# A change to a kernel

A Trainium2 kernel in raw Bass. Each change is traced through the code before it is run; then its result is given, and at the end why.

## The inputs

From the reference program:

~~~python
kernel_name = 'mk_adj_preln_d2_adj_r2_20bb8a'
~~~

The reference program's inputs, by name, type and shape:

~~~text
x: float32 [8, 1024, 128]
adj: float32 [1024, 1024]
L0_gnn_Ws: float32 [3, 128, 128]
L0_gnn_bias: float32 [128]
L1_gnn_weight_1: float32 [128, 128, 7]
~~~

## The kernel

This version passes the check below. Parts that the changes do not touch are left out, as marked.

~~~python
from contextlib import ExitStack
import concourse.bass as bass
from concourse import mybir
F32 = mybir.dt.float32
F16 = mybir.dt.float16
BF16 = mybir.dt.bfloat16
I32 = mybir.dt.int32
ALU = mybir.AluOpType
ACT = mybir.ActivationFunctionType
AX = mybir.AxisListType
ABSMAX = bass.bass_isa.ReduceOp.absmax
P = 128
EXPONENT = 0x7F800000
TINY = 2.0 ** -100
PART = 2.0 ** 14
H_SCALE = 2.0 ** 11
EPS = 1e-5
def build(nc, x, adj_t, w0, bias, w1, out):
    T2, _, HC = x.shape
    M = T2 // 2
    N = M * P
    F = bias.shape[0]
    HB = HC // F
    NB = [3, 4]
    DIAG = N + P
    J1 = 2 * M
    LOADS = M // 2
    BOUND = PART / (F * 2)
    adj_pairs = adj_t.rearrange("(i k p) m -> i p k m", p=P, k=2)
    x_pairs = x.rearrange("(i k) p n -> i p k n", k=2)
    with ExitStack() as ctx:
        def sb(name, shape, dt=F32):
            return ctx.enter_context(nc.sbuf_tensor(name, shape, dt))
        def sem(name):
            return ctx.enter_context(nc.semaphore(name))
        G = sb("G", [P, 3, 2 * M, HC])
        work = sb("work", [P, 4 * N])
        stage = [work[:, h * 2 * N:(h + 1) * 2 * N].rearrange("p (k m) -> p k m", k=2) for h in range(2)]
# ... lines 39 to 42 left out
        ATh_all = sb("ATh", [P, M * DIAG], F16)
        ATl_all = sb("ATl", [P, M * DIAG], F16)
        ATh, ATl = (t[:, 0:M * N].rearrange("p (k m) -> p k m", k=M) for t in (ATh_all, ATl_all))
        ATh_diag, ATl_diag = (t[:, :].rearrange("p (k m) -> p k m", m=DIAG)[:, :, 0:P]
                              for t in (ATh_all, ATl_all))
        ADh = sb("ADh", [P, M, P], F16)
        ADl = sb("ADl", [P, M, P], F16)
# ... lines 50 to 52 left out
        w0_in = sb("w0_in", [P, 3, F])
# ... lines 54 to 58 left out
        offdiag = sb("offdiag", [P, P], F16)
        bias_b = sb("bias_b", [P, F])
        deg_sb = Zl[1][0:1, 0:2 * N // HC, :].rearrange("p m n -> p (m n)").bitcast(F32)
# ... lines 62 to 69 left out
        asum = [sb(f"asum{h}", [P, 2]) for h in range(2)]
        ascale = [sb(f"ascale{h}", [P, 2]) for h in range(2)]
# ... lines 72 to 92 left out
        pw = sb("pw", [P, 16, 6])
        psA = ctx.enter_context(nc.psum_tensor("psA", [P, 2, 512], F32))
        psT = ctx.enter_context(nc.psum_tensor("psT", [P, 2, 512], F32))
        psW = ctx.enter_context(nc.psum_tensor("psW", [P, HB, 512], F32))
        deg_row = [psA[0:1, v, :] for v in range(2)]
# ... lines 98 to 105 left out
        S = {n: sem(n) for n in names}
# ... lines 107 to 112 left out
        def tile(j, t):
            return G[:, j, t, :]
        def by_batch(ap):
            return ap.rearrange("p (b f) -> p b f", f=F)
        def two_batches(ap, e):
            return by_batch(ap)[:, 2 * e:2 * e + 2, :]
        TARGET = [1, 0, 2, 1, 0]
        SOURCE = {0: 2, 2: 1, 3: 1, 6: 2, 7: 2, 8: 1, 9: 1}
        SPLIT_NO = {0: 0, 2: 1, 3: 2, 6: 3, 7: 4, 8: 5, 9: 6}
        block = ctx.enter_context(nc.Block())
        @block.sync
        def _(sp):
            sp.dma_start(w0_in[:, :, :], w0.rearrange("k i o -> i k o")).then_inc(w_in0, 16)
            def load_x(i):
                if i >= 2:
                    sp.wait_ge(x_in[i % 2], 16 * (i // 2))
                sp.dma_start(G[:, 0, 2 * i:2 * i + 2, :], x_pairs[i]).then_inc(x_in[i % 2], 16)
            def load_adj(i):
                if i >= 2:
                    sp.wait_ge(at_lo, 2 * (i - 1))
                sp.dma_start(stage[i % 2], adj_pairs[i]).then_inc(adj_in[i % 2], 16)
            load_x(0)
            load_adj(0)
            sp.dma_start(bias_b[:, :], bias.partition_broadcast(P)).then_inc(bias_in, 16)
            load_x(1)
            load_adj(1)
            load_x(2)
            for i in range(2, LOADS):
                load_x(i + 1)
                load_adj(i)
            for i in range(LOADS + 1, 2 * LOADS):
                load_x(i)
            sp.dma_start(w1_in[:, :, :], w1.rearrange("k i o -> i k o")).then_inc(w_in1, 16)
            with sp.Fori(0, 2 * M) as t:
                sp.wait_ge(bank_free, t + 8 * M + 3)
                sp.dma_start(out[t], tile(0, t)).then_inc(out_done, 16)
            sp.wait_ge(out_done, 16 * 2 * M)
        @block.gpsimd
        def _(pool):
            nc.gpsimd.memset(ident[:, :], 0.0).then_inc(consts, 1)
            nc.gpsimd.memset(offdiag[:, :], 1.0).then_inc(consts, 1)
            nc.gpsimd.memset(one[:, :], 1.0).then_inc(consts, 1)
            pool.wait_ge(consts, 3)
            for t, v in ((ident, 1.0), (offdiag, 0.0)):
                nc.gpsimd.affine_select(out=t[:, :], in_=t[:, :], compare_op=ALU.not_equal, fill=v, base=0,
                                        pattern=[[-1, P]], channel_multiplier=1).then_inc(consts, 1)
            pool.wait_ge(w_max, 1)
            nc.gpsimd.partition_all_reduce(wgmax[:, 0:1], wmax[:, 0:1], P, ABSMAX).then_inc(w_gmax, 1)
            pool.wait_ge(consts, 5)
            pool.wait_ge(bias_in, 16)
            def add_bias(t):
                pool.wait_ge(xn_done, t + 1)
                pool.nop(nofuse=True)
                nc.gpsimd.tensor_tensor(by_batch(tile(0, t)), by_batch(tile(0, t)),
                                        bias_b[:, :].unsqueeze(1).broadcast_to([P, HB, F]), ALU.add).then_inc(bias_added, 1)
            with pool.Fori(0, LOADS) as i:
                add_bias(2 * i)
                add_bias(2 * i + 1)
                for v in range(2):
                    k = 2 * i + v
                    for at, ad, ready in ((ATh_diag, ADh, at_hi), (ATl_diag, ADl, at_lo)):
                        pool.wait_ge(ready, k + 1)
                        nc.gpsimd.tensor_copy(ad[:, k, :], at[:, k, :]).then_inc(ad_copied, 1)
                    pool.wait_ge(ad_copied, 2 * k + 2)
                    pool.nop(nofuse=True)
                    for at in (ATh_diag, ATl_diag):
                        last = nc.gpsimd.tensor_tensor(at[:, k, :], at[:, k, :], offdiag[:, :], ALU.mult)
                    last.then_inc(at_masked, 1)
            for v in range(2):
                add_bias(M + v)
            pool.wait_ge(f_max, 1)
            for i in range(2):
                nc.gpsimd.partition_all_reduce(fgmax[:, i:i + 1], fmax[:, i:i + 1], P, ABSMAX).then_inc(f_gmax, 1)
            with pool.Fori(M + 2, 2 * M) as t:
                add_bias(t)
            pool.wait_ge(w_max, 2)
            nc.gpsimd.partition_all_reduce(wgmax[:, 1:2], wmax[:, 1:2], P, ABSMAX).then_inc(w_gmax, 1)
            for n, q in enumerate(q for q in SPLIT_NO if q):
                pool.wait_ge(half_max, n + 1)
                c = q % 2
                nc.gpsimd.partition_all_reduce(hgmax[:, c:c + 1], hmax[:, c:c + 1], P, ABSMAX).then_inc(half_gmax, 1)
        @block.scalar
        def _(act):
            def deviation(call, v):
                act.wait_ge(ln_var, call + 1)
                nc.scalar.activation(sd[:, v, :], var[:, v, :], ACT.Sqrt).then_inc(ln_sd, 1)
            def normalise(tiles):
                for t, u in tiles:
                    for b in range(HB):
                        last = nc.scalar.activation(xn[u][:, b * F:(b + 1) * F], tile(0, t)[:, b * F:(b + 1) * F],
                                                    ACT.Identity, scale=rstd[:, u, b:b + 1], bias=shift[:, u, b:b + 1])
                    last.then_inc(xn_done, 1)
            def transposed_hi(j, u):
                act.wait_ge(xT_done, j + 1)
                nc.scalar.activation(hTh[u][:, :], psT[:, u, :], ACT.Relu).then_inc(hT_hi, 1)
            def columns(j, t, layer, z=None, m=None, halves=(0, 1)):
                k = NB[layer] - 1
                addends = slice(F, (k if z is not None else k + 1) * F)
                for e in halves:
                    act.wait_ge(hw_done, 2 * j + e + 1)
                    if z is not None:
                        nc.scalar.activation(two_batches(Zh[z][:, m, :], e), psW[:, 2 * e:2 * e + 2, k * F:(k + 1) * F],
                                             ACT.Copy, scale=zw[:, layer, bass.ds(m, 1)])
                    ps = psW[:, 2 * e:2 * e + 2, addends].rearrange("p b (k f) -> p k b f", f=F)
                    to = G[:, 1:1 + ps.shape[1], t, 2 * e * F:2 * (e + 1) * F].rearrange("p k (b f) -> p k b f", f=F)
                    nc.scalar.activation(to, ps, ACT.Copy, scale=wback[:, layer:layer + 1]).then_inc(cols_done, 1)
            def weights_hi(layer):
                act.wait_ge(w_scale, layer + 1)
                nc.scalar.activation(Wh[layer][:, :], wcat[layer][:, 0:NB[layer], :].rearrange("p k o -> p (k o)"),
                                     ACT.Copy, scale=wscale[:, layer:layer + 1]).then_inc(w_hi, 1)
            def split_hi_tile(q, m):
                c = q % 2
                scale = zscale0[:, :] if q == 0 else zscale[:, c, :]
                nc.scalar.activation(Zh[q % 3][:, m, :], tile(SOURCE[q], m + c * M), ACT.Copy,
                                     scale=scale[:, bass.ds(m, 1)]).then_inc(z_hi, 1)
            def split_hi(q):
                act.wait_ge(scale_ready, SPLIT_NO[q] + 1)
                if q == 0:
                    for m in range(M):
                        split_hi_tile(q, m)
                else:
                    with act.Fori(0, M) as m:
                        split_hi_tile(q, m)
            def column_sums(r):
                act.wait_ge(adj_in[r % 2], 16 * (r // 2 + 1))
                for v in range(2):
                    last = nc.scalar.activation(junk[v], stage[r % 2][:, v, :], ACT.Abs, accum_out=asum[r % 2][:, v:v + 1])
                last.then_inc(a_sum, 1)
            def adjacency_hi(r):
                act.wait_ge(a_scale, r + 1)
                for v in range(2):
                    nc.scalar.activation(ATh[:, 2 * r + v, :], stage[r % 2][:, v, :], ACT.Copy,
                                         scale=ascale[r % 2][:, v:v + 1]).then_inc(at_hi, 1)
            deviation(0, slice(0, 2))
            column_sums(0)
            act.wait_ge(ln_shift, 1)
            normalise([(0, 0)])
            weights_hi(0)
            normalise([(1, 1)])
            deviation(1, slice(0, 2))
            for r in range(2 * LOADS + 1):
                def finish(v):
                    if r:
                        z, m = (1, 2 * (r - 1) + v - M) if r > LOADS else (None, None)
                        columns(2 * (r - 1) + v, 2 * (r - 1) + v, 0, z, m)
                def transposed(v):
                    if r < 2 * LOADS:
                        transposed_hi(2 * r + v, v)
                def normalise_next(v):
                    if r < 2 * LOADS - 1:
                        if v == 0:
                            act.wait_ge(ln_shift, r + 2)
                        normalise([(2 * (r + 1) + v, v)])
                finish(0)
                transposed(0)
                if r == 0:
                    transposed(1)
                    adjacency_hi(0)
                normalise_next(0)
                if r == LOADS:
                    act.wait_ge(degrees, LOADS)
                    nc.scalar.copy(deg_sb[0:1, 512:2 * 512], deg_row[1]).then_inc(deg_copied, 1)
                finish(1)
                if r:
                    transposed(1)
                if r == LOADS:
                    act.wait_ge(dinv_step, 1)
                    nc.scalar.activation(root[:, :], root_in[:, :], ACT.Sqrt).then_inc(dinv_step, 1)
                normalise_next(1)
                if r < 2 * LOADS - 2:
                    deviation(r + 2, slice(0, 2))
                if 0 < r < LOADS:
                    adjacency_hi(r)
                if r < LOADS - 1:
                    column_sums(r + 1)
                if r == LOADS:
                    split_hi(0)
                    act.wait_ge(f_scaled, 1)
            weights_hi(1)
            split_hi(2)
            def follow(c, m, u, last=False):
                j = m - 1 + J1 + c * M
                finished = (j, m - 1 + c * M, 1, (4 + c) % 3, m - 1)
                transposed_hi(j, 1 - u)
                deviation(j + 1 - J1 + 2 * LOADS, u)
                columns(*finished, halves=(0,))
                act.wait_ge(ln_shift, j + 1 - J1 + 2 * LOADS + 1)
                normalise([(m + c * M, u)])
                if c == 1 and last:
# ... lines 302 to 328 left out
                split_hi(q)
        @block.tensor
        def _(pe):
            def products(q, m, bank, ks, arriving=False, first=0, final=M - 1):
                zh, zl = Zh[q % 3], Zl[q % 3]
                for k in ks:
                    if arriving:
                        pe.wait_ge(z_lo, k + 1)
                    for a, z in ((ATh, zh), (ATh, zl), (ATl, zh)):
                        last = nc.tensor.matmul(psA[:, bank, :], a[:, k, bass.ts(m, P)], z[:, k, :],
                                                start=(k == first and z is zh and a is ATh),
                                                stop=(k == final and a is ATl))
                if ks[-1] == final:
                    last.then_inc(mm_done, 1)
            def chain_transpose(j, u):
                pe.wait_ge(xn_done, j + 1)
                pe.wait_ge(hT_lo, j + 1)
                for b in range(HB):
                    last = nc.tensor.transpose(psT[:, u, b * F:(b + 1) * F], xn[u][:, b * F:(b + 1) * F], ident[:, :])
                last.then_inc(xT_done, 1)
            def chain_weights(j, u, layer, halves=(0, 1)):
                pe.wait_ge(hT_hi, j + 1)
                n = NB[layer] * F
                for e in halves:
                    pe.wait_ge(psW_free, 2 * j + e + 1)
                    for b in (2 * e, 2 * e + 1):
                        for w in (Wh, Wl):
                            nc.tensor.matmul(psW[:, b, 0:n], hTh[u][:, b * F:(b + 1) * F], w[layer][:, :],
                                             start=(w is Wh), stop=False)
                    pe.wait_ge(hT_lo, j + 3)
                    for b in (2 * e, 2 * e + 1):
                        last = nc.tensor.matmul(psW[:, b, 0:n], hTl[u][:, b * F:(b + 1) * F], Wh[layer][:, :],
                                                start=False, stop=True)
                    last.then_inc(hw_done, 1)
            def slot(q, m, bank):
                pe.wait_ge(bank_free, m + q * M + 1)
                products(q, m, bank, range(M))
            def slot_with_chain(q, m, bank, j, u, last_tile=None):
                pe.wait_ge(bank_free, m + q * M + 1)
                products(q, m, bank, range(M - 2))
                chain_transpose(j, u)
                products(q, m, bank, range(M - 2, M - 1))
                if last_tile is not None:
                    pe.wait_ge(z_lo, last_tile)
                products(q, m, bank, range(M - 1, M))
                chain_weights(j, u, 1)
            pe.wait_ge(consts, 5)
            def pair_transpose(r):
                for v in range(2):
                    chain_transpose(2 * r + v, v)
            def pair_degrees(r):
                for k in (2 * r, 2 * r + 1):
                    pe.wait_ge(at_masked, k + 1)
                    for a in (ATh, ATl):
                        for n in range(2):
                            last = nc.tensor.matmul(deg_row[n], abackb[:, k:k + 1], a[:, k, n * 512:(n + 1) * 512],
                                                    start=(k == 0 and a is ATh), stop=(k == M - 1 and a is ATl))
                last.then_inc(degrees, 1)
            for r in range(LOADS):
                pair_transpose(r)
                if r:
                    chain_weights(2 * r - 1, 1, 0)
                else:
                    pe.wait_ge(w_lo, 1)
                chain_weights(2 * r, 0, 0)
                if r:
                    pair_degrees(r - 1)
            pair_transpose(LOADS)
            chain_weights(M - 1, 1, 0, halves=(0,))
            pair_degrees(LOADS - 1)
            chain_weights(M - 1, 1, 0, halves=(1,))
            pe.wait_ge(deg_copied, 2)
            for m in range(M):
                last = nc.tensor.matmul(deg_ps[:, m:m + 1], deg_sb[0:1, m * P:(m + 1) * P], one[0:1, :], start=True, stop=True)
            last.then_inc(deg_ready, 1)
            chain_weights(M, 0, 0)
            pair_transpose(LOADS + 1)
            pe.wait_ge(deg_read, 3)
            pe.wait_ge(bank_free, 1)
            products(0, 0, 0, range(M), arriving=True)
            for s in range(1, LOADS + 1):
                r = LOADS + s
                if 1 < s < LOADS:
                    pair_transpose(r)
                pe.wait_ge(bank_free, s + 1)
                products(0, s, s % 2, range(M // 2))
                chain_weights(2 * r - 1, 1, 0)
                products(0, s, s % 2, range(M // 2, M))
                if s < LOADS:
                    chain_weights(2 * r, 0, 0)
            for m in range(LOADS + 1, M):
                slot(0, m, m % 2)
            pe.wait_ge(zc_lo, 2 * M)
            with pe.Fori(0, LOADS) as i:
                for u in range(2):
                    slot(1, 2 * i + u, u)
            pe.wait_ge(w_lo, 2)
            for c in range(2):
                q = 2 + c
                z_all = M * (SPLIT_NO[q] + 1)
                if c == 0:
                    pe.wait_ge(z_lo, z_all)
                    slot(q, 0, 0)
                    slot(q, 1, 1)
                    chain_transpose(J1, 0)
                    pe.wait_ge(bank_free, 2 + q * M + 1)
                    products(q, 2, 0, range(2))
                    chain_weights(J1, 0, 1)
# ... lines 437 to 440 left out
                else:
                    pe.wait_ge(z_lo, z_all - 1)
                    slot_with_chain(q, 0, 0, J1 + M - 1, 1, last_tile=z_all)
                    slot_with_chain(q, 1, 1, J1 + M, 0)
# ... lines 445 to 447 left out
                        m = 2 * i + (1 if u else 2)
                        slot_with_chain(q, m, u, m - 1 + J1 + c * M, 1 - u)
                slot_with_chain(q, M - 1, 1, M - 2 + J1 + c * M, 0)
            pe.wait_ge(zc_lo, 4 * M)
            pe.wait_ge(bank_free, 4 * M + 1)
            products(4, 0, 0, range(1, M - 1), first=1, final=0)
            chain_transpose(J1 + 2 * M - 1, 1)
# ... lines 455 to 462 left out
            slot(4, M - 1, 1)
            for q in range(5, 10):
                if q == 5:
                    pe.wait_ge(zc_lo, 6 * M)
                else:
                    pe.wait_ge(z_lo, M * (SPLIT_NO[q] + 1))
                with pe.Fori(0, LOADS) as i:
                    for u in range(2):
                        slot(q, 2 * i + u, u)
        @block.vector
        def _(dve):
            def powers(src, n, w, call):
                t = pw[:, n, :]
                nc.vector.tensor_scalar(t[:, 0:w], src, TINY, None, ALU.max).then_inc(pow2_step, 1)
                dve.wait_ge(pow2_step, 3 * call + 1)
                nc.vector.tensor_scalar(t[:, 2:2 + w].bitcast(I32), t[:, 0:w].bitcast(I32), EXPONENT, None,
                                        ALU.bitwise_and).then_inc(pow2_step, 1)
                dve.wait_ge(pow2_step, 3 * call + 2)
                nc.vector.reciprocal(t[:, 4:4 + w], t[:, 2:2 + w]).then_inc(pow2_step, 1)
                dve.wait_ge(pow2_step, 3 * call + 3)
                return t[:, 2:2 + w], t[:, 4:4 + w]
            CALL = {"w0": 0, "f0": 1 + LOADS, "w1": 2 + LOADS, 2: 3 + LOADS, "f1": 4 + LOADS,
                    3: 5 + LOADS, 6: 6 + LOADS, 7: 7 + LOADS, 8: 8 + LOADS, 9: 9 + LOADS}
            SLOT_OF_PW = {k: n for n, k in enumerate(["a0", "a1", *CALL])}
            def weights_cat(layer):
                return wcat[layer][:, 0:NB[layer], :].rearrange("p k o -> p (k o)")
            def weights_maximum(layer):
                dve.wait_ge(w_combined, 2 * layer + 1)
                if layer == 0:
                    dve.wait_ge(w_combined, 2)
                nc.vector.tensor_reduce(wmax[:, layer:layer + 1], weights_cat(layer), AX.X, ALU.max,
                                        apply_absolute_value=True).then_inc(w_max, 1)
            def weights_scale(layer):
                dve.wait_ge(w_gmax, layer + 1)
                p, rp = powers(wgmax[:, layer:layer + 1], SLOT_OF_PW[f"w{layer}"], 1, CALL[f"w{layer}"])
                nc.vector.tensor_scalar(wback[:, layer:layer + 1], p, 1.0 / (PART * H_SCALE), None, ALU.mult)
                nc.vector.tensor_scalar(wscale[:, layer:layer + 1], rp, PART, None, ALU.mult).then_inc(w_scale, 1)
            def weights_lo(layer):
                dve.wait_ge(w_scale, layer + 1)
                dve.wait_ge(w_hi, layer + 1)
                nc.vector.scalar_tensor_tensor(Wl[layer][:, :], weights_cat(layer), wscale[:, layer:layer + 1],
                                               Wh[layer][:, :], ALU.mult, ALU.subtract).then_inc(w_lo, 1)
# ... lines 505 to 518 left out
            def factors(call, v):
                dve.wait_ge(ln_sd, call + 1)
                nc.vector.reciprocal(r0[:, v, :], sd[:, v, :]).then_inc(ln_r0, 1)
                dve.wait_ge(ln_r0, call + 1)
                nc.vector.tensor_tensor(nt[:, v, :], r0[:, v, :], var[:, v, :], ALU.mult).then_inc(ln_n1, 1)
                dve.wait_ge(ln_n1, call + 1)
                nc.vector.scalar_tensor_tensor(nt2[:, v, :], nt[:, v, :], -0.5 * H_SCALE, r0[:, v, :],
                                               ALU.mult, ALU.mult).then_inc(ln_n2, 1)
                dve.wait_ge(ln_n2, call + 1)
                nc.vector.scalar_tensor_tensor(rstd[:, v, :], nt2[:, v, :], 1.5 * H_SCALE, r0[:, v, :],
                                               ALU.add, ALU.mult).then_inc(ln_rstd, 1)
                dve.wait_ge(ln_rstd, call + 1)
                nc.vector.scalar_tensor_tensor(shift[:, v, :], moments[:, v, :, 0], -1.0, rstd[:, v, :],
                                               ALU.mult, ALU.mult).then_inc(ln_shift, 1)
            def transposed_lo(j, u):
                dve.wait_ge(hT_hi, j + 1)
                nc.vector.scalar_tensor_tensor(hTl[u][:, :], psT[:, u, :], 0.0, hTh[u][:, :],
                                               ALU.max, ALU.subtract).then_inc(hT_lo, 1)
# ... lines 537 to 550 left out
            def evacuate(q, m, bank):
                p, c = q // 2, q % 2
                g = m + q * M
                t = tile(TARGET[p], m + c * M)
                back = alpha0[:, p // 2, :] if p in (0, 2) else alpha[:, c, :]
                dve.wait_ge(mm_done, g + 1)
                nc.vector.scalar_tensor_tensor(t, psA[:, bank, :], back[:, bass.ds(m, 1)], t,
                                               ALU.mult, ALU.add).then_inc(bank_free, 1)
                if p in (0, 2, 3):
                    dve.wait_ge(bank_free, g + 3)
                    nc.vector.tensor_reduce(tmax[:, c, bass.ds(m, 1)], t, AX.X, ALU.max,
                                            apply_absolute_value=True).then_inc(row_max, 1)
# ... lines 563 to 569 left out
            def half_scale(q):
# ... lines 571 to 573 left out
                nc.vector.tensor_scalar(zscale[:, c, :], frow[:, layer, :], rp, PART, ALU.mult,
                                        ALU.mult).then_inc(scale_ready, 1)
                nc.vector.tensor_scalar(zback[:, c:c + 1], pq, 1.0 / PART, None, ALU.mult).then_inc(hm_step, 1)
                dve.wait_ge(hm_step, 2 * n)
                nc.vector.tensor_scalar(alpha[:, c, :], avec[:, layer, :], zback[:, c:c + 1], None, ALU.mult)
                dve.wait_ge(scale_ready, n + 1)
            def split_lo_tile(q, m):
                c = q % 2
                scale = zscale0[:, :] if q == 0 else zscale[:, c, :]
                dve.wait_ge(z_hi, m + M * SPLIT_NO[q] + 1)
                nc.vector.scalar_tensor_tensor(Zl[q % 3][:, m, :], tile(SOURCE[q], m + c * M),
                                               scale[:, bass.ds(m, 1)], Zh[q % 3][:, m, :],
                                               ALU.mult, ALU.subtract).then_inc(z_lo, 1)
            def split_lo(q, first, n):
                if q == 0:
                    for m in range(first, first + n):
                        split_lo_tile(q, m)
                else:
                    with dve.Fori(first, first + n) as m:
                        split_lo_tile(q, m)
            def layer_scale(layer):
                dve.wait_ge(f_gmax, layer + 1)
                wp = pw[:, SLOT_OF_PW[f"w{layer}"], :]
                pf, rpf = powers(fgmax[:, layer:layer + 1], SLOT_OF_PW[f"f{layer}"], 1, CALL[f"f{layer}"])
                f = fb[:, 2 * layer:2 * layer + 1]
                b = fb[:, 2 * layer + 1:2 * layer + 2]
                nc.vector.tensor_scalar(f, rpf, wp[:, 4:5], BOUND, ALU.mult, ALU.mult).then_inc(f_step, 1)
                nc.vector.tensor_scalar(b, pf, wp[:, 2:3], 1.0 / BOUND, ALU.mult, ALU.mult).then_inc(f_step, 1)
                dve.wait_ge(f_step, 2 * layer + 2)
                if layer == 0:
                    nc.vector.tensor_scalar(zscale0[:, :], frow[:, 0, :], f, None, ALU.mult).then_inc(scale_ready, 1)
                nc.vector.tensor_scalar(zw[:, layer, :], frow[:, layer, :], f, wback[:, layer:layer + 1],
                                        ALU.mult, ALU.mult).then_inc(f_scaled, 1)
                nc.vector.tensor_scalar(alpha0[:, layer, :], avec[:, layer, :], b, None, ALU.mult).then_inc(f_scaled, 1)
                dve.wait_ge(f_scaled, 2 * layer + 2)
            nc.vector.memset(avec[:, 1, :], 1.0).then_inc(bank_free, 2)
            nc.vector.memset(tmax[:, :, :], 0.0).then_inc(hT_lo, 2)
            nc.vector.memset(pw[:, 0, :], 0.0).then_inc(psW_free, 2)
            dve.wait_ge(w_in0, 16)
            nc.vector.tensor_tensor(w0_in[:, 0, :], w0_in[:, 0, :], w0_in[:, 2, :], ALU.subtract).then_inc(w_combined, 1)
            nc.vector.tensor_scalar(w0_in[:, 2, :], w0_in[:, 2, :], 2.0, None, ALU.mult).then_inc(w_combined, 1)
            def degree_factors():
                dve.wait_ge(deg_ready, 1)
                nc.vector.tensor_scalar(positive[:, :], deg_ps, 0.0, None, ALU.is_gt).then_inc(deg_read, 1)
                nc.vector.tensor_scalar(root_in[:, :], deg_ps, 0.0, None, ALU.is_le).then_inc(deg_read, 1)
                dve.wait_ge(deg_read, 2)
                nc.vector.tensor_tensor(deg[:, :], positive[:, :], deg_ps, ALU.mult).then_inc(deg_read, 1)
# ... lines 621 to 641 left out
                nc.vector.tensor_scalar(avec[:, 0, :], dinv[:, :], -1.0, None, ALU.mult)
            def pair_statistics(r):
                dve.wait_ge(x_in[r % 2], 16 * (r // 2 + 1))
                statistics(r, [(2 * r, 0), (2 * r + 1, 1)], slice(0, 2))
            def column_scales(r):
                h = r % 2
                dve.wait_ge(a_sum, r + 1)
                p, rp = powers(asum[h][:, :], h, 2, r + 1)
                nc.vector.tensor_scalar(ascale[h][:, :], rp, PART, None, ALU.mult).then_inc(a_scale, 1)
                nc.vector.tensor_scalar(aback[:, 2 * r:2 * r + 2], p, 1.0 / PART, None, ALU.mult)
                nc.vector.tensor_scalar(abackb[:, 2 * r:2 * r + 2], p, 1.0 / PART, None, ALU.mult)
            pair_statistics(0)
            weights_maximum(0)
            factors(0, slice(0, 2))
            weights_scale(0)
            column_scales(0)
            pair_statistics(1)
            weights_lo(0)
            for r in range(2 * LOADS + 1):
                def finish(v):
                    if r:
                        z, m = (1, 2 * (r - 1) + v - M) if r > LOADS else (None, None)
                        first_columns(2 * (r - 1) + v, 2 * (r - 1) + v, 0, z, m)
                def transposed(v):
                    if r < 2 * LOADS:
                        transposed_lo(2 * r + v, v)
                def next_factors(n):
                    if n < 2 * LOADS:
                        dve.wait_ge(xn_done, 2 * n)
                        factors(n, slice(0, 2))
                if r == 0:
                    next_factors(1)
                finish(0)
                transposed(0)
                if r > LOADS:
                    evacuate(0, r - LOADS - 1, (r - LOADS - 1) % 2)
                if r < 2 * LOADS - 2:
                    pair_statistics(r + 2)
                if r == LOADS:
                    dve.wait_ge(degrees, LOADS)
                    nc.vector.tensor_copy(deg_sb[0:1, 0:512], deg_row[0]).then_inc(deg_copied, 1)
                finish(1)
                transposed(1)
                if r == LOADS:
                    degree_factors()
                if r < LOADS:
                    for v in range(2):
                        k = 2 * r + v
                        dve.wait_ge(at_hi, k + 1)
                        nc.vector.scalar_tensor_tensor(ATl[:, k, :], stage[r % 2][:, v, :], ascale[r % 2][:, v:v + 1],
                                                       ATh[:, k, :], ALU.mult, ALU.subtract).then_inc(at_lo, 1)
                        if v == 0:
                            next_factors(r + 2)
                if r < LOADS - 1:
                    column_scales(r + 1)
                if r == LOADS:
                    layer_scale(0)
                    split_lo(0, 0, M)
                if r >= LOADS:
                    next_factors(r + 2)
            dve.wait_ge(w_in1, 16)
            nc.vector.tensor_tensor(w1_in[:, 1:4, :], w1_in[:, 1:4, :], w1_in[:, 4:7, :], ALU.add).then_inc(w_combined, 1)
            weights_maximum(1)
            weights_scale(1)
            weights_lo(1)
            for m in range(LOADS, M):
                evacuate(0, m, m % 2)
            half_maximum(2)
            evacuate(1, 0, 0)
# ... lines 711 to 771 left out
_INS = ["x", "adj", "L0_gnn_Ws", "L0_gnn_bias", "L1_gnn_weight_1"]
def kernel(**inputs):
# ... lines 774 to 779 left out
    B, N, F = a["x"].shape
# ... lines 781 to 784 left out
    for name in _INS:
        v = _np.ascontiguousarray(a[name])
        arrays[f"in_{name}_dram"] = v
        args.append(nc.dram_tensor(f"in_{name}_dram", v.shape, _mybir.dt.from_np(v.dtype), kind="ExternalInput").ap())
    shape = arrays["in_x_dram"].shape
    args.append(nc.dram_tensor("out_0_dram", shape, _mybir.dt.float32, kind="ExternalOutput").ap())
# ... lines 791 to 795 left out
~~~

## The check

Each version is built for the chip and then run in the instruction-level simulator with its race detector on. The run must end, and the outputs must be finite and agree with the reference within bounds. A version can fail by a data race, a semaphore race, a deadlock, NaN or inf, wrong values, a read of memory that it has not written, or a refusal by the build. The simulator fills memory that was never written with NaN and refuses most reads of bytes that still belong to an earlier tile.

## Change 1, to the kernel above

~~~diff
--- before.py
+++ after.py
@@ -25,6 +25,7 @@
     DIAG = N + P
     J1 = 2 * M
     LOADS = M // 2
+    EARLY = 2
     BOUND = PART / (F * 2)
     adj_pairs = adj_t.rearrange("(i k p) m -> i p k m", p=P, k=2)
     x_pairs = x.rearrange("(i k) p n -> i p k n", k=2)
@@ -119,10 +120,13 @@
         TARGET = [1, 0, 2, 1, 0]
         SOURCE = {0: 2, 2: 1, 3: 1, 6: 2, 7: 2, 8: 1, 9: 1}
         SPLIT_NO = {0: 0, 2: 1, 3: 2, 6: 3, 7: 4, 8: 5, 9: 6}
+        def tiles_split(q):
+            return 0 if q == 0 else EARLY + M * (SPLIT_NO[q] - 1)
+        def parts_from_psum(tiles):
+            return 2 * (tiles - EARLY)
         block = ctx.enter_context(nc.Block())
         @block.sync
         def _(sp):
-            sp.dma_start(w0_in[:, :, :], w0.rearrange("k i o -> i k o")).then_inc(w_in0, 16)
             def load_x(i):
                 if i >= 2:
                     sp.wait_ge(x_in[i % 2], 16 * (i // 2))
@@ -131,16 +135,16 @@
                 if i >= 2:
                     sp.wait_ge(at_lo, 2 * (i - 1))
                 sp.dma_start(stage[i % 2], adj_pairs[i]).then_inc(adj_in[i % 2], 16)
+            load_adj(0)
+            sp.dma_start(w0_in[:, :, :], w0.rearrange("k i o -> i k o")).then_inc(w_in0, 16)
             load_x(0)
-            load_adj(0)
+            load_adj(1)
+            load_x(1)
             sp.dma_start(bias_b[:, :], bias.partition_broadcast(P)).then_inc(bias_in, 16)
-            load_x(1)
-            load_adj(1)
             load_x(2)
             for i in range(2, LOADS):
-                load_x(i + 1)
                 load_adj(i)
-            for i in range(LOADS + 1, 2 * LOADS):
+            for i in range(3, 2 * LOADS):
                 load_x(i)
             sp.dma_start(w1_in[:, :, :], w1.rearrange("k i o -> i k o")).then_inc(w_in1, 16)
             with sp.Fori(0, 2 * M) as t:
@@ -165,25 +169,27 @@
                 pool.nop(nofuse=True)
                 nc.gpsimd.tensor_tensor(by_batch(tile(0, t)), by_batch(tile(0, t)),
                                         bias_b[:, :].unsqueeze(1).broadcast_to([P, HB, F]), ALU.add).then_inc(bias_added, 1)
-            with pool.Fori(0, LOADS) as i:
-                add_bias(2 * i)
-                add_bias(2 * i + 1)
-                for v in range(2):
-                    k = 2 * i + v
-                    for at, ad, ready in ((ATh_diag, ADh, at_hi), (ATl_diag, ADl, at_lo)):
-                        pool.wait_ge(ready, k + 1)
-                        nc.gpsimd.tensor_copy(ad[:, k, :], at[:, k, :]).then_inc(ad_copied, 1)
-                    pool.wait_ge(ad_copied, 2 * k + 2)
-                    pool.nop(nofuse=True)
-                    for at in (ATh_diag, ATl_diag):
-                        last = nc.gpsimd.tensor_tensor(at[:, k, :], at[:, k, :], offdiag[:, :], ALU.mult)
-                    last.then_inc(at_masked, 1)
+            def mask(k):
+                for at, ad, ready in ((ATh_diag, ADh, at_hi), (ATl_diag, ADl, at_lo)):
+                    pool.wait_ge(ready, k + 1)
+                    nc.gpsimd.tensor_copy(ad[:, k, :], at[:, k, :]).then_inc(ad_copied, 1)
+                pool.wait_ge(ad_copied, 2 * k + 2)
+                pool.nop(nofuse=True)
+                for at in (ATh_diag, ATl_diag):
+                    last = nc.gpsimd.tensor_tensor(at[:, k, :], at[:, k, :], offdiag[:, :], ALU.mult)
+                last.then_inc(at_masked, 1)
+            with pool.Fori(0, M - 2) as k:
+                mask(k)
             for v in range(2):
-                add_bias(M + v)
+                add_bias(v)
+            for v in range(2):
+                mask(M - 2 + v)
+            for v in range(2):
+                add_bias(2 + v)
             pool.wait_ge(f_max, 1)
             for i in range(2):
                 nc.gpsimd.partition_all_reduce(fgmax[:, i:i + 1], fmax[:, i:i + 1], P, ABSMAX).then_inc(f_gmax, 1)
-            with pool.Fori(M + 2, 2 * M) as t:
+            with pool.Fori(4, 2 * M) as t:
                 add_bias(t)
             pool.wait_ge(w_max, 2)
             nc.gpsimd.partition_all_reduce(wgmax[:, 1:2], wmax[:, 1:2], P, ABSMAX).then_inc(w_gmax, 1)
@@ -227,12 +233,8 @@
                                      scale=scale[:, bass.ds(m, 1)]).then_inc(z_hi, 1)
             def split_hi(q):
                 act.wait_ge(scale_ready, SPLIT_NO[q] + 1)
-                if q == 0:
-                    for m in range(M):
-                        split_hi_tile(q, m)
-                else:
-                    with act.Fori(0, M) as m:
-                        split_hi_tile(q, m)
+                with act.Fori(0, M) as m:
+                    split_hi_tile(q, m)
             def column_sums(r):
                 act.wait_ge(adj_in[r % 2], 16 * (r // 2 + 1))
                 for v in range(2):
@@ -243,18 +245,30 @@
                 for v in range(2):
                     nc.scalar.activation(ATh[:, 2 * r + v, :], stage[r % 2][:, v, :], ACT.Copy,
                                          scale=ascale[r % 2][:, v:v + 1]).then_inc(at_hi, 1)
+            column_sums(0)
+            adjacency_hi(0)
+            column_sums(1)
+            adjacency_hi(1)
             deviation(0, slice(0, 2))
-            column_sums(0)
             act.wait_ge(ln_shift, 1)
             normalise([(0, 0)])
+            column_sums(2)
+            normalise([(1, 1)])
+            adjacency_hi(2)
             weights_hi(0)
-            normalise([(1, 1)])
+            transposed_hi(0, 0)
+            column_sums(3)
+            transposed_hi(1, 1)
             deviation(1, slice(0, 2))
-            for r in range(2 * LOADS + 1):
+            adjacency_hi(3)
+            act.wait_ge(ln_shift, 2)
+            normalise([(2, 0), (3, 1)])
+            deviation(2, slice(0, 2))
+            for r in range(1, 2 * LOADS + 1):
                 def finish(v):
-                    if r:
-                        z, m = (1, 2 * (r - 1) + v - M) if r > LOADS else (None, None)
-                        columns(2 * (r - 1) + v, 2 * (r - 1) + v, 0, z, m)
+                    t = 2 * (r - 1) + v
+                    z, m = (t // M, t % M) if t >= EARLY else (None, None)
+                    columns(t, t, 0, z, m)
                 def transposed(v):
                     if r < 2 * LOADS:
                         transposed_hi(2 * r + v, v)
@@ -263,31 +277,25 @@
                         if v == 0:
                             act.wait_ge(ln_shift, r + 2)
                         normalise([(2 * (r + 1) + v, v)])
+                if r == 2:
+                    act.wait_ge(scale_ready, 1)
+                    for m in range(EARLY):
+                        split_hi_tile(0, m)
+                    act.wait_ge(f_scaled, 1)
                 finish(0)
-                transposed(0)
-                if r == 0:
-                    transposed(1)
-                    adjacency_hi(0)
-                normalise_next(0)
-                if r == LOADS:
+                if r == 1:
                     act.wait_ge(degrees, LOADS)
                     nc.scalar.copy(deg_sb[0:1, 512:2 * 512], deg_row[1]).then_inc(deg_copied, 1)
+                transposed(0)
+                normalise_next(0)
                 finish(1)
-                if r:
-                    transposed(1)
-                if r == LOADS:
+                transposed(1)
+                if r == 1:
                     act.wait_ge(dinv_step, 1)
                     nc.scalar.activation(root[:, :], root_in[:, :], ACT.Sqrt).then_inc(dinv_step, 1)
                 normalise_next(1)
                 if r < 2 * LOADS - 2:
                     deviation(r + 2, slice(0, 2))
-                if 0 < r < LOADS:
-                    adjacency_hi(r)
-                if r < LOADS - 1:
-                    column_sums(r + 1)
-                if r == LOADS:
-                    split_hi(0)
-                    act.wait_ge(f_scaled, 1)
             weights_hi(1)
             split_hi(2)
             def follow(c, m, u, last=False):
@@ -329,11 +337,9 @@
                 split_hi(q)
         @block.tensor
         def _(pe):
-            def products(q, m, bank, ks, arriving=False, first=0, final=M - 1):
+            def products(q, m, bank, ks, first=0, final=M - 1):
                 zh, zl = Zh[q % 3], Zl[q % 3]
                 for k in ks:
-                    if arriving:
-                        pe.wait_ge(z_lo, k + 1)
                     for a, z in ((ATh, zh), (ATh, zl), (ATl, zh)):
                         last = nc.tensor.matmul(psA[:, bank, :], a[:, k, bass.ts(m, P)], z[:, k, :],
                                                 start=(k == first and z is zh and a is ATh),
@@ -384,48 +390,61 @@
                             last = nc.tensor.matmul(deg_row[n], abackb[:, k:k + 1], a[:, k, n * 512:(n + 1) * 512],
                                                     start=(k == 0 and a is ATh), stop=(k == M - 1 and a is ATl))
                 last.then_inc(degrees, 1)
-            for r in range(LOADS):
-                pair_transpose(r)
-                if r:
-                    chain_weights(2 * r - 1, 1, 0)
+            def first_slots(k):
+                if k < EARLY:
+                    pe.wait_ge(z_lo, k + 1)
                 else:
-                    pe.wait_ge(w_lo, 1)
-                chain_weights(2 * r, 0, 0)
-                if r:
-                    pair_degrees(r - 1)
-            pair_transpose(LOADS)
-            chain_weights(M - 1, 1, 0, halves=(0,))
+                    pe.wait_ge(zc_lo, parts_from_psum(k + 1))
+                for m in range(2):
+                    products(0, m, m, range(k, k + 1))
+            pair_transpose(0)
+            pe.wait_ge(w_lo, 1)
+            chain_weights(0, 0, 0)
+            for r in range(LOADS - 1):
+                pair_degrees(r)
+            pair_transpose(1)
+            chain_weights(1, 1, 0, halves=(0,))
             pair_degrees(LOADS - 1)
-            chain_weights(M - 1, 1, 0, halves=(1,))
+            chain_weights(1, 1, 0, halves=(1,))
             pe.wait_ge(deg_copied, 2)
             for m in range(M):
                 last = nc.tensor.matmul(deg_ps[:, m:m + 1], deg_sb[0:1, m * P:(m + 1) * P], one[0:1, :], start=True, stop=True)
             last.then_inc(deg_ready, 1)
-            chain_weights(M, 0, 0)
-            pair_transpose(LOADS + 1)
+            chain_weights(2, 0, 0)
             pe.wait_ge(deg_read, 3)
-            pe.wait_ge(bank_free, 1)
-            products(0, 0, 0, range(M), arriving=True)
-            for s in range(1, LOADS + 1):
-                r = LOADS + s
-                if 1 < s < LOADS:
+            pe.wait_ge(bank_free, 2)
+            for r in range(2, LOADS + 1):
+                pair_transpose(r)
+                if r == 2:
+                    for k in range(EARLY):
+                        first_slots(k)
+                chain_weights(2 * r - 1, 1, 0)
+                first_slots(2 * r - 2)
+                chain_weights(2 * r, 0, 0)
+                if r < LOADS:
+                    first_slots(2 * r - 1)
+            for m in range(2, LOADS + 2):
+                r = LOADS - 1 + m
+                if r < 2 * LOADS:
                     pair_transpose(r)
-                pe.wait_ge(bank_free, s + 1)
-                products(0, s, s % 2, range(M // 2))
+                if m == 2:
+                    first_slots(M - 1)
+                pe.wait_ge(bank_free, m + 1)
+                products(0, m, m % 2, range(M // 2))
                 chain_weights(2 * r - 1, 1, 0)
-                products(0, s, s % 2, range(M // 2, M))
-                if s < LOADS:
+                products(0, m, m % 2, range(M // 2, M))
+                if r < 2 * LOADS:
                     chain_weights(2 * r, 0, 0)
-            for m in range(LOADS + 1, M):
+            for m in range(LOADS + 2, M):
                 slot(0, m, m % 2)
-            pe.wait_ge(zc_lo, 2 * M)
+            pe.wait_ge(zc_lo, parts_from_psum(2 * M))
             with pe.Fori(0, LOADS) as i:
                 for u in range(2):
                     slot(1, 2 * i + u, u)
             pe.wait_ge(w_lo, 2)
             for c in range(2):
                 q = 2 + c
-                z_all = M * (SPLIT_NO[q] + 1)
+                z_all = tiles_split(q) + M
                 if c == 0:
                     pe.wait_ge(z_lo, z_all)
                     slot(q, 0, 0)
@@ -448,7 +467,7 @@
                         m = 2 * i + (1 if u else 2)
                         slot_with_chain(q, m, u, m - 1 + J1 + c * M, 1 - u)
                 slot_with_chain(q, M - 1, 1, M - 2 + J1 + c * M, 0)
-            pe.wait_ge(zc_lo, 4 * M)
+            pe.wait_ge(zc_lo, parts_from_psum(3 * M))
             pe.wait_ge(bank_free, 4 * M + 1)
             products(4, 0, 0, range(1, M - 1), first=1, final=0)
             chain_transpose(J1 + 2 * M - 1, 1)
@@ -463,9 +482,9 @@
             slot(4, M - 1, 1)
             for q in range(5, 10):
                 if q == 5:
-                    pe.wait_ge(zc_lo, 6 * M)
+                    pe.wait_ge(zc_lo, parts_from_psum(4 * M))
                 else:
-                    pe.wait_ge(z_lo, M * (SPLIT_NO[q] + 1))
+                    pe.wait_ge(z_lo, tiles_split(q) + M)
                 with pe.Fori(0, LOADS) as i:
                     for u in range(2):
                         slot(q, 2 * i + u, u)
@@ -481,7 +500,7 @@
                 nc.vector.reciprocal(t[:, 4:4 + w], t[:, 2:2 + w]).then_inc(pow2_step, 1)
                 dve.wait_ge(pow2_step, 3 * call + 3)
                 return t[:, 2:2 + w], t[:, 4:4 + w]
-            CALL = {"w0": 0, "f0": 1 + LOADS, "w1": 2 + LOADS, 2: 3 + LOADS, "f1": 4 + LOADS,
+            CALL = {"w0": 2, "f0": 1 + LOADS, "w1": 2 + LOADS, 2: 3 + LOADS, "f1": 4 + LOADS,
                     3: 5 + LOADS, 6: 6 + LOADS, 7: 7 + LOADS, 8: 8 + LOADS, 9: 9 + LOADS}
             SLOT_OF_PW = {k: n for n, k in enumerate(["a0", "a1", *CALL])}
             def weights_cat(layer):
@@ -580,17 +599,13 @@
             def split_lo_tile(q, m):
                 c = q % 2
                 scale = zscale0[:, :] if q == 0 else zscale[:, c, :]
-                dve.wait_ge(z_hi, m + M * SPLIT_NO[q] + 1)
+                dve.wait_ge(z_hi, m + tiles_split(q) + 1)
                 nc.vector.scalar_tensor_tensor(Zl[q % 3][:, m, :], tile(SOURCE[q], m + c * M),
                                                scale[:, bass.ds(m, 1)], Zh[q % 3][:, m, :],
                                                ALU.mult, ALU.subtract).then_inc(z_lo, 1)
             def split_lo(q, first, n):
-                if q == 0:
-                    for m in range(first, first + n):
-                        split_lo_tile(q, m)
-                else:
-                    with dve.Fori(first, first + n) as m:
-                        split_lo_tile(q, m)
+                with dve.Fori(first, first + n) as m:
+                    split_lo_tile(q, m)
             def layer_scale(layer):
                 dve.wait_ge(f_gmax, layer + 1)
                 wp = pw[:, SLOT_OF_PW[f"w{layer}"], :]
@@ -608,7 +623,7 @@
                 dve.wait_ge(f_scaled, 2 * layer + 2)
             nc.vector.memset(avec[:, 1, :], 1.0).then_inc(bank_free, 2)
             nc.vector.memset(tmax[:, :, :], 0.0).then_inc(hT_lo, 2)
-            nc.vector.memset(pw[:, 0, :], 0.0).then_inc(psW_free, 2)
+            nc.vector.memset(pw[:, 15, :], 0.0).then_inc(psW_free, 2)
             dve.wait_ge(w_in0, 16)
             nc.vector.tensor_tensor(w0_in[:, 0, :], w0_in[:, 0, :], w0_in[:, 2, :], ALU.subtract).then_inc(w_combined, 1)
             nc.vector.tensor_scalar(w0_in[:, 2, :], w0_in[:, 2, :], 2.0, None, ALU.mult).then_inc(w_combined, 1)
@@ -646,65 +661,75 @@
             def column_scales(r):
                 h = r % 2
                 dve.wait_ge(a_sum, r + 1)
-                p, rp = powers(asum[h][:, :], h, 2, r + 1)
+                p, rp = powers(asum[h][:, :], h, 2, r if r < 2 else r + 1)
                 nc.vector.tensor_scalar(ascale[h][:, :], rp, PART, None, ALU.mult).then_inc(a_scale, 1)
                 nc.vector.tensor_scalar(aback[:, 2 * r:2 * r + 2], p, 1.0 / PART, None, ALU.mult)
                 nc.vector.tensor_scalar(abackb[:, 2 * r:2 * r + 2], p, 1.0 / PART, None, ALU.mult)
+            def adjacency_lo(r):
+                for v in range(2):
+                    k = 2 * r + v
+                    dve.wait_ge(at_hi, k + 1)
+                    nc.vector.scalar_tensor_tensor(ATl[:, k, :], stage[r % 2][:, v, :], ascale[r % 2][:, v:v + 1],
+                                                   ATh[:, k, :], ALU.mult, ALU.subtract).then_inc(at_lo, 1)
+            def next_factors(n):
+                if n < 2 * LOADS:
+                    if n:
+                        dve.wait_ge(xn_done, 2 * n)
+                    factors(n, slice(0, 2))
+            column_scales(0)
+            weights_maximum(0)
+            adjacency_lo(0)
             pair_statistics(0)
-            weights_maximum(0)
-            factors(0, slice(0, 2))
+            column_scales(1)
+            next_factors(0)
+            adjacency_lo(1)
             weights_scale(0)
-            column_scales(0)
             pair_statistics(1)
+            column_scales(2)
+            adjacency_lo(2)
             weights_lo(0)
-            for r in range(2 * LOADS + 1):
+            transposed_lo(0, 0)
+            column_scales(3)
+            transposed_lo(1, 1)
+            next_factors(1)
+            adjacency_lo(3)
+            pair_statistics(2)
+            next_factors(2)
+            for r in range(1, 2 * LOADS + 1):
                 def finish(v):
-                    if r:
-                        z, m = (1, 2 * (r - 1) + v - M) if r > LOADS else (None, None)
-                        first_columns(2 * (r - 1) + v, 2 * (r - 1) + v, 0, z, m)
+                    t = 2 * (r - 1) + v
+                    z, m = (t // M, t % M) if t >= EARLY else (None, None)
+                    first_columns(t, t, 0, z, m)
                 def transposed(v):
                     if r < 2 * LOADS:
                         transposed_lo(2 * r + v, v)
-                def next_factors(n):
-                    if n < 2 * LOADS:
-                        dve.wait_ge(xn_done, 2 * n)
-                        factors(n, slice(0, 2))
-                if r == 0:
-                    next_factors(1)
+                if r == 1:
+                    dve.wait_ge(degrees, LOADS)
+                    nc.vector.tensor_copy(deg_sb[0:1, 0:512], deg_row[0]).then_inc(deg_copied, 1)
                 finish(0)
                 transposed(0)
-                if r > LOADS:
-                    evacuate(0, r - LOADS - 1, (r - LOADS - 1) % 2)
+                if r == LOADS + 1:
+                    for m in range(2):
+                        evacuate(0, m, m)
+                elif r > LOADS + 1:
+                    evacuate(0, r - LOADS, (r - LOADS) % 2)
                 if r < 2 * LOADS - 2:
                     pair_statistics(r + 2)
-                if r == LOADS:
-                    dve.wait_ge(degrees, LOADS)
-                    nc.vector.tensor_copy(deg_sb[0:1, 0:512], deg_row[0]).then_inc(deg_copied, 1)
+                if r == 1:
+                    degree_factors()
                 finish(1)
                 transposed(1)
-                if r == LOADS:
-                    degree_factors()
-                if r < LOADS:
-                    for v in range(2):
-                        k = 2 * r + v
-                        dve.wait_ge(at_hi, k + 1)
-                        nc.vector.scalar_tensor_tensor(ATl[:, k, :], stage[r % 2][:, v, :], ascale[r % 2][:, v:v + 1],
-                                                       ATh[:, k, :], ALU.mult, ALU.subtract).then_inc(at_lo, 1)
-                        if v == 0:
-                            next_factors(r + 2)
-                if r < LOADS - 1:
-                    column_scales(r + 1)
-                if r == LOADS:
+                if r == 1:
                     layer_scale(0)
-                    split_lo(0, 0, M)
-                if r >= LOADS:
-                    next_factors(r + 2)
+                    for m in range(EARLY):
+                        split_lo_tile(0, m)
+                next_factors(r + 2)
             dve.wait_ge(w_in1, 16)
             nc.vector.tensor_tensor(w1_in[:, 1:4, :], w1_in[:, 1:4, :], w1_in[:, 4:7, :], ALU.add).then_inc(w_combined, 1)
             weights_maximum(1)
             weights_scale(1)
             weights_lo(1)
-            for m in range(LOADS, M):
+            for m in range(LOADS + 1, M):
                 evacuate(0, m, m % 2)
             half_maximum(2)
             evacuate(1, 0, 0)
~~~

### Trace

1. Hunks in the diff's order.
 - Adds `EARLY = 2`, `tiles_split` and `parts_from_psum` (constants for `z_hi`, `z_lo`, `zc_lo`).
 - sync: adjacency pairs load first, and `w0`, `bias` and x loads move (`adj_in`, `x_in`, `w_in0`, `bias_in`; `stage`, `G[:,0]`).
 - gpsimd: `mask(k)` is split from `add_bias` (`at_masked`, `ad_copied`, `bias_added`).
 - scalar: all four `column_sums`/`adjacency_hi` move before the loop, which starts at r = 1. The degree copy, the `root` Sqrt and two early `split_hi_tile` calls move to r = 1 and 2.
 - tensor: `arriving` goes and `first_slots` arrives (psA banks 0 and 1). Degrees come before tile 1's weights half, with new `zc_lo` waits.
 - vector: CALL numbers, the `pw` memset slot, `adjacency_lo`, and the degree copy placed at the head of r = 1.

2. Sizes. `psW` has HB banks, and `two_batches` with e in (0, 1) covers four batches, so HB = 4. `deg_row` is two rows of 512 covering N, so N = 1024, M = 8, LOADS = 4. The x loop has 16 tiles.

3. Sync queue. Does a load wait on something behind it? `load_adj(2)` waits `at_lo >= 2`, which comes from `adjacency_lo(0)` and needs only `adj_in[0] = 16`. `load_adj(3)` waits `at_lo >= 4`. `load_x(2)` waits `x_in[0] >= 16`, already issued. Stage 0 is overwritten only after `at_lo` 2, and each `at_lo` follows its `at_hi`, so both readers are finished. Closed.

4. Scalar and vector prologues. Scalar: `column_sums(0)`, then `adjacency_hi(0)` on `a_scale >= 1`. Vector: `column_scales(0)` on `a_sum >= 1`, then `adjacency_lo(0)` on `at_hi` 1 and 2, then `column_scales(1)` on `a_sum >= 2`. Scalar reaches `deviation(0)` after `a_scale` 2, and vector then takes `next_factors(0)` on `ln_sd >= 1`. `column_scales(2)` needs `a_sum` 3, issued after `normalise([(0, 0)])`, which needs `ln_shift` 1, already posted by vector. `transposed_lo(0, 0)` needs `hT_hi` 1, from `xT_done` 1, from `xn_done` 1. No cycle shows; statistics is partly left out.

5. `powers` call numbers. a0 uses 0, a1 uses 1, w0 uses 2, a2 uses 3, a3 uses 4, f0 uses 5. The vector order is `column_scales(0)`, `column_scales(1)`, `weights_scale(0)`, `column_scales(2)`, `column_scales(3)`, `layer_scale(0)`: 0, 1, 2, 3, 4, 5. These match `3 * call + 1`. The memset moves from slot 0 to slot 15. SLOT_OF_PW fills slots 0 to 11, so slot 15 is unused by it.

6. gpsimd. It masks k = 0..5, then adds bias to tiles 0 and 1, then masks 6 and 7. The bias adds need `xn_done` 1 and 2, both posted by the scalar prologue. Masks 6 and 7 need `at_hi` and `at_lo` 7 and 8, from `adjacency_hi(3)` and `adjacency_lo(3)`, both before the main loops. So `at_masked` reaches 8.

7. Tensor prologue. `pair_transpose(0)` needs `xn_done` 1, 2 and `hT_lo` 1, 2, the latter from the memset's `.then_inc(hT_lo, 2)`. `chain_weights(0, 0, 0)` waits `psW_free >= 2 * 0 + e + 1`, that is 1 and 2. The memset `nc.vector.memset(pw[:, 15, :], 0.0).then_inc(psW_free, 2)` supplies exactly 2. It also waits `hT_lo >= 3`, met by `transposed_lo(0, 0)`. Then `for r in range(LOADS - 1): pair_degrees(r)` covers r = 0, 1, 2 and leaves `degrees` at 3. `pair_transpose(1)` needs `xn_done` 4 and `hT_lo` 4, and both come.

8. Next on tensor: `chain_weights(1, 1, 0, halves=(0,))`. With j = 1, e = 0 it waits `psW_free >= 3`. Only after it does `pair_degrees(LOADS - 1)` run and take `degrees` to 4. So who makes `psW_free` 3?

9. Incrementers of `psW_free`. The printed scalar `columns` ends in `.then_inc(cols_done, 1)`. The gpsimd and sync blocks are printed whole and have none. On tensor, `hw_done`, `xT_done` and `degrees` are the counters of the instructions it reaches here. On vector, `transposed_lo`, `factors`, `column_scales`, `adjacency_lo`, `weights_lo` and `powers` have none. The bank is released in turn by the vector reader of psW, `first_columns`, whose body is left out. Its first call in the new text is `finish(0)` at r = 1.

10. What stands in front of that call on vector? The new loop body begins:
`if r == 1:` / `dve.wait_ge(degrees, LOADS)` / `nc.vector.tensor_copy(deg_sb[0:1, 0:512], deg_row[0])`, and only then `finish(0)`. The queue is in order, so vector holds at `degrees >= 4`. Tensor stands at `psW_free >= 3` with `degrees` 3. Each needs what lies behind the other's wait.

11. Could another engine break it? Scalar at r = 1 does its `finish(0)`, which takes `hw_done` 1 and 2 and raises only `cols_done`, then waits `degrees >= LOADS` as well. gpsimd finishes `add_bias` up to tile 3 and waits on `f_max`, which follows the degrees. Sync finishes its loads and waits on `bank_free`. Could statistics raise `psW_free`? It works on x tiles and touches no psW; a stray increment there would let tensor overwrite psW before tile 0 was read. The threshold `2 * j + e + 1` over a seed of 2 wants one release per tile half, after that half is read, and tile 0 has not been read by vector.

12. Comparison with the earlier text. There, at r = LOADS, `finish(0)` came first, then the `degrees` wait, then `finish(1)`. Tensor's `chain_weights(M - 1, 1, 0, halves=(0,))` needed `psW_free` 15, given by the first half of `first_columns(6)` in `finish(0)`. The vector order was reversed by the change, while tensor kept the weights half before the last degrees.

13. Remaining places, briefly. `zc_lo` constants: parts come from 14 layer-0 tiles at two each, so `parts_from_psum(16)` = 28, `parts_from_psum(24)` = 44, `parts_from_psum(32)` = 60, consistent. `z_lo` for q = 2: `tiles_split(2)` = 2, plus 8 gives 10, consistent with two early tiles. `first_slots` keeps groups open in psA banks 0 and 1, one group per bank, each started at k = 0 only. `deg_sb` in `Zl[1]` is read before any z = 1 tile is written (t >= 8). None of these is reached.

14. Weighing. No earlier fault shows. The wait cycle of steps 8 to 11 holds on every schedule: vector waits for the fourth `degrees`, tensor waits for the third `psW_free`, and scalar queues behind the same degrees. The only unseen link is the body of `first_columns`, and its position alone decides. The forecast is a deadlock.

Verdict before the run: it deadlocks (chance of passing: 4 in 100).

### Result

The version deadlocked.

~~~text
DeadlockException: Deadlock detected!
simulate(): machine quiescent with 48 timeline(s) still parked — deadlock:
  core 0 I-1119: parked on SemWait { wait: SyncWait { sync_type: semaphore, id: 147, ant_name: Some("psW_free"), wait_mode: sem_ge_imm, wait_value: Some(3), wait_reg: None }, receive_overhead_ns: 29 }
  core 0 I-177: parked on SemWait { wait: SyncWait { sync_type: semaphore, id: 129, ant_name: Some("f_max"), wait_mode: sem_ge_imm, wait_value: Some(1), wait_reg: None }, receive_overhead_ns: 35 }
~~~

## Trying a fix

Steps 8 to 10 found this fault. I-1119 is the tensor queue at `psW_free` 3, above the seed of 2, with `degrees` at 3 while vector waits for 4 before `finish(0)`. Pool's `f_max` follows. Vector must run `finish(0)` before its degree wait, as scalar already does.

~~~diff
--- before.py
+++ after.py
@@ -704,8 +704,8 @@
                     if r < 2 * LOADS:
                         transposed_lo(2 * r + v, v)
+                finish(0)
                 if r == 1:
                     dve.wait_ge(degrees, LOADS)
                     nc.vector.tensor_copy(deg_sb[0:1, 0:512], deg_row[0]).then_inc(deg_copied, 1)
-                finish(0)
                 transposed(0)
                 if r == LOADS + 1:
~~~

Tile 0 needs `hw_done` 2 and likely `bias_added` 1, both reachable before the last degrees. Its release lets tensor post `degrees` 4, then both copies and `deg_ready` follow. `transposed(0)` stays behind the copy, matching scalar. No count changes. The new risk is a fault hidden behind the deadlock, in the left-out `first_columns` or statistics, or in the reordered first slots; the printed counts of those slots close, so passing is likely. Chance of passing: 83 in 100.

The patched version passed the check.

The run confirms that `finish(0)` ahead of the `degrees` wait breaks the cycle, and that nothing hid behind it in the simulator; the patched version was not run on a chip. It cures the fault. It gives up vector's degree copy ahead of tile 0's columns, so that copy now also stands behind them. Issuing `pair_degrees(LOADS - 1)` before tensor's first half is another place. The forecast's `bias_added` need is a guess at left-out lines.

## Why change 1 failed

Each engine takes its own waits in order, so a wait must not stand ahead of an increment that its own supplier needs first. The rule comes from the code's waits. Before the change, vector's `finish(0)` came ahead of its `degrees` wait, which protected the same order of halves on tensor. A chip would hang too: the Trainium skill's page on debugging hangs names an unsatisfiable set of semaphore waits as a cause (not run).

The trace in hindsight. Step 10 decided it, with step 8, and both hold. Step 3 is false in one clause: `at_lo` 2 does not need only `adj_in[0] = 16`, because vector first takes `dve.wait_ge(w_in0, 16)`; that load is issued ahead of `load_adj(2)`, so the conclusion stands. Step 1 is loose: three `pair_degrees` calls come before tile 1's weights, and the fourth stands between the two halves. Steps 9 and 11 rested on left-out bodies, `first_columns` as the releaser and statistics as not one. Step 14 is therefore false where it calls the body of `first_columns` the only unseen link. The parked wait at 3 fits both, and so does the pass once `finish(0)` went ahead of the `degrees` wait, though neither prints the releaser. The failing run never reached the later counts of step 13; the patched version keeps those lines and passed with them.

To carry over. When a change moves a wait ahead of an increment that the same engine makes, such as the release of a buffer, check that the engine which must satisfy that wait does not first wait, directly or through another engine, for that increment.
